# A change to a kernel

A Trainium2 kernel in raw Bass. Each change is traced through the code before it is run; then its result is given, and at the end why.

## The inputs

The reference program's inputs, by name, type and shape:

~~~text
x: float32 [4, 512, 128]
ctx_1024: float32 [4, 154, 128]
g_xattn: float32 [2]
g_ffn: float32 [2]
L0_xattn_Wq: float32 [128, 128]
L0_xattn_bq: float32 [128]
L0_xattn_Wk: float32 [128, 128]
L0_xattn_bk: float32 [128]
L0_xattn_Wv: float32 [128, 128]
L0_xattn_bv: float32 [128]
L0_xattn_Wo: float32 [128, 128]
L0_xattn_bo: float32 [128]
L0_ffn_w_gate: float32 [384, 128]
L0_ffn_w_up: float32 [384, 128]
L0_ffn_w_down: float32 [128, 384]
L1_xattn_Wq: float32 [128, 128]
L1_xattn_bq: float32 [128]
L1_xattn_Wk: float32 [128, 128]
L1_xattn_bk: float32 [128]
L1_xattn_Wv: float32 [128, 128]
L1_xattn_bv: float32 [128]
L1_xattn_Wo: float32 [128, 128]
L1_xattn_bo: float32 [128]
L1_ffn_wf: float32 [128, 128]
L1_ffn_uf: float32 [128, 128]
L1_ffn_bf: float32 [128]
L1_ffn_wi: float32 [128, 128]
L1_ffn_ui: float32 [128, 128]
L1_ffn_bi: float32 [128]
L1_ffn_wc: float32 [128, 128]
L1_ffn_uc: float32 [128, 128]
L1_ffn_bc: float32 [128]
L1_ffn_wo: float32 [128, 128]
L1_ffn_uo: float32 [128, 128]
L1_ffn_bo: float32 [128]
L1_ffn_in_c: float32 [128]
~~~

## The kernel

This version passes the check below. Parts that the changes do not touch are left out, as marked.

~~~python
from contextlib import ExitStack
import numpy as np
import concourse.bass as bass
from concourse import mybir
F32 = mybir.dt.float32
F32R = mybir.dt.float32r
I16 = mybir.dt.int16
U16 = mybir.dt.uint16
ALU = mybir.AluOpType
ACT = mybir.ActivationFunctionType
AX = mybir.AxisListType
P = 128
B, T, C = 4, 512, 128
TT = T // P
S = 154
H, D = 16, 8
G, J = 4, 4
NF = 3
TAIL0 = S - 32
OWN = P - TAIL0
SCALE = float(D) ** -0.5
EPS = 1e-5
NEG = -2.0 ** 126
QMAX = 32767.0
WMAX = 7.0
SMIN = 1e-12
NBLK = 36
PARTS = 4
SLOTS = 20
TILES = H + G
ROUNDS = 6
EARLY, LAST = 3, 13
PRING = 8
SRING = 2
MRING = 3
FRING = 7
WQ, WV, WO = 0, 1, 2
WL1 = 3
WF, UF, WI, UI, WC, UC, WOUT, UOUT = range(6, 14)
NW = 14
BQ, BF, BI, BC, INC, BK = 0, 2, 3, 4, 5, 6
NCOL = BK + 2 * G
RV, RO, RFO, RG = 0, 2, 4, 5
def max_units(layer):
    units = []
    for qt in range(TT):
        heads, keys = (J, P) if layer == 1 and qt == 0 else (J // 2, S)
        units += [(qt, h, heads, keys) for h in range(0, H, heads)]
    return units
UNITS = [max_units(0), max_units(1)]
def late(layer, b):
    return b == 0 or (layer == 1 and b == B - 1)
def units_at(layer, i, slot):
    n = len(UNITS[layer])
    share = lambda k: range(n * k // (EARLY + LAST), n * (k + 1) // (EARLY + LAST))
    taken = []
    if slot < LAST and 0 <= i + 1 < B:
        first = 0 if slot == 0 and late(layer, i + 1) else slot + EARLY
        taken += [(i + 1, u) for k in range(first, slot + EARLY + 1) for u in share(k)]
    if slot >= SLOTS - EARLY and i + 2 < B and not late(layer, i + 2):
        taken += [(i + 2, u) for u in share(slot - SLOTS + EARLY)]
    return taken
def units_before(n):
    return sum(len(UNITS[m // B]) for m in range(n))
PE_PLAN = [(1, "tail0", -1), (2, "tail1", -1), (4, "pre", 2), (6, "q", 2), (6, "round0", 0), (8, "wo", -1),
           (9, "round1", 0), (13, "round2", 0), (14, "top", 1), (15, "post", -1), (16, "state0", -1), (17, "step0", -1),
           (17, "round3", 0), (17, "state1", -1), (18, "step1", -1), (18, "state2", -1), (19, "step2", -1)]
ACT_PLAN = [(5, "pre", 2), (7, "q", 2), (14, "top", 1), (16, "post", -1), (17, "step0", -1), (18, "step1", -1),
            (19, "step2", -1)]
DVE_PLAN = [(0, "stat pre", 2), (3, "pre", 2), (3, "div0", -1), (4, "div1", -1), (5, "div2", -1), (6, "div3", -1),
            (7, "q", 2), (9, "wo", -1), (10, "stat post", -1), (13, "top", 1), (14, "post", -1), (16, "amax", -1),
            (19, "step", -1)]
MISC_USERS = ("wo", "pre", "q", "post", "top")
WEIGHTS_AT = (0, B, 3)
def planned(plan, layer, i, slot):
    for at, what, shift in plan:
        if at == slot and 0 <= i + shift < B and (i >= 0 or shift < 2) and (layer == 1 or not what.startswith(("step", "state"))) and (layer == 0 or what != "amax"):
            yield what, i + shift
def norm_order():
    order = []
    for layer in range(2):
        for i in range(-2, B + 1):
            order += [(kind, layer, b) for kind, b in (("pre", i + 2), ("post", i - 1)) if 0 <= b < B]
    return order
NORMS = norm_order()
norm_no = {name: k for k, name in enumerate(NORMS)}
def misc_plan():
    order = []
    for layer in range(2):
        order += [(what, layer, b) for b in range(2) for what in ("pre", "q")]
        for i in range(-1, B + 1):
            for slot in range(SLOTS):
                order += [(what, layer, b) for what, b in planned(PE_PLAN, layer, i, slot) if what in MISC_USERS]
                if (layer, i, slot) == WEIGHTS_AT:
                    order += [("w", 0), ("w", 1), ("w", 2)]
        if layer == 0:
            for k in range(5):
                order += [("gt", k), ("gb", k)]
    return order
def program(nc, x, w, wkr, ctxT, tailT, wffn, cols, rows, consts, out):
    with ExitStack() as ctx:
        def sb(name, shape, dt=F32):
            return ctx.enter_context(nc.sbuf_tensor("sb_" + name, shape, dt))
        def bank(name):
            return ctx.enter_context(nc.psum_tensor("ps_" + name, [P, 512], F32))
        def sem(name):
            return ctx.enter_context(nc.semaphore(name))
# ... lines 108 to 110 left out
        tail_sb = sb("tail", [P, B, P])
        wf_sb = sb("wf", [P, NBLK, 32])
        wabs = sb("wabs", [P, 3, NBLK])
        wkr_sb = sb("wkr", [P, 2, G, P])
        wfT = sb("wfT", [P, 9, C])
        cols_sb = sb("cols", [P, NCOL])
        lcols = sb("lcols", [P, 2 * G])
        hcols = sb("hcols", [P, NCOL])
        rows_sb = sb("rows", [P, 6, C])
        tg = sb("tg", [P, 4])
        bog = sb("bog", [P, 2, C])
        bvt = sb("bvt", [P, 2, C])
        consts_sb = sb("consts", [P, 3 * P + 35])
        ident = consts_sb[:, 0:P]
        cmask = consts_sb[:, P:3 * P + 32]
        own = consts_sb[:, 3 * P + 32:3 * P + 33]
        lowrow = consts_sb[:, 3 * P + 33:3 * P + 34]
        keyrow = consts_sb[:, 3 * P + 34:3 * P + 35]
        identr = sb("identr", [P, P], F32R)
        maskr = sb("maskr", [P, 2 * P + 32], F32R)
        maskM, maskT, maskE = maskr[:, 0:P], maskr[:, P:2 * P], maskr[:, 2 * P:2 * P + 32]
        ones = sb("ones", [P, P])
        stat6 = sb("stat6", [P, 4, TT, 6])
        mv = sb("mv", [P, 4, TT, 2])
# ... lines 135 to 140 left out
        KT = sb("KT", [P, B, G, P], F32R)
        V4 = sb("V4", [P, B, G, J, 32])
        VT = sb("VT", [P, B, G, 64])
        kf = sb("kf", [P, 2, 308])
        kh = sb("kh", [P, 2, 308], F32R)
# ... lines 146 to 150 left out
        amax = sb("amax", [P, 5, 12])
# ... lines 152 to 155 left out
        with ExitStack() as stretch:
            def sb_here(name, shape, dt=F32):
                return stretch.enter_context(nc.sbuf_tensor("sb_" + name, shape, dt))
# ... lines 159 to 172 left out
        with ExitStack() as stretch:
            def sb_here(name, shape, dt=F32):
                return stretch.enter_context(nc.sbuf_tensor("sb_" + name, shape, dt))
# ... lines 176 to 183 left out
        top = [bank(f"top{n}") for n in range(MRING)]
        pv = [bank(f"pv{n}") for n in range(2)]
        misc = bank("misc")
        fbank = score + top + pv
        ybank = score + pv
        kbank = score + top
        x_in = [sem(f"x_in{b}") for b in range(B)]
        w_in, small_in, k_in, tail_in, wl_in, wf_in = (
            sem(n) for n in ("w_in", "small_in", "k_in", "tail_in", "wl_in", "wf_in"))
        const_r = sem("const_r")
        gates = sem("gates")
        hcol_r, lcol_r = sem("hcol_r"), sem("lcol_r")
        bias_r = sem("bias_r")
        ones_r, half_r = sem("ones_r"), sem("half_r")
        q4_clear, kd_clear = sem("q4_clear"), sem("kd_clear")
# ... lines 199 to 201 left out
        kf_r, kh_r, k4_r = sem("kf_r"), sem("kh_r"), sem("k4_r")
# ... lines 203 to 243 left out
        def fill_misc(pe, name):
            if use[name] > 0:
                pe.wait_ge(*misc_read(misc_uses[use[name] - 1]))
        def weight(n):
            return wsb[:, n, :]
        @block.sync
        def _(sp):
            xd = x.rearrange("b (t p) c -> p b t c", p=P)
            sp.dma_start(xr[:, 0:TT, :], xd[:, 0]).then_inc(x_in[0], 16)
            sp.dma_start(wsb[:, 0:WL1, :], w[:, 0:WL1, :]).then_inc(w_in, 16)
            sp.dma_start(ctx_sb[:, :, :], ctxT).then_inc(k_in, 16)
            sp.dma_start(wkr_sb[:, :, :, :], wkr).then_inc(k_in, 16)
            sp.dma_start(tail_sb[:, :, :], tailT).then_inc(tail_in, 16)
            for b in range(1, B):
                sp.dma_start(xr[:, TT * b:TT * b + TT, :], xd[:, b]).then_inc(x_in[b], 16)
            sp.dma_start(wf_sb[:, :, :], wffn).then_inc(wf_in, 16)
            sp.dma_start(wsb[:, WL1:NW, :], w[:, WL1:NW, :]).then_inc(wl_in, 16)
            def queries(layer, b):
                n = B * layer + b
                sp.wait_ge(q4_clear, 3 * layer + min(b, 2) + 1)
                if n >= 3:
                    sp.wait_ge(score_r, TILES * (n - 2))
                for a, (src, ready) in enumerate(((qh, qh_r), (ql, ql_r), (qh, qh_r))):
                    sp.wait_ge(ready, n + 1)
                    sp.dma_start(Q4[n % 3][a:P:PARTS, :, :].bitcast(F32),
                                 src[:, n % 2, :].bitcast(F32)).then_inc(q_in[n % 3], 16)
            def tops(layer, b):
                n = B * layer + b
                sp.wait_ge(nmT_r, n + 1)
                for a in range(2):
                    sp.dma_start(Q4[n % 3][3 + PARTS * a:P:32, :, :].bitcast(F32),
                                 nmT[16 * a:16 * a + 16, n % 2, :].bitcast(F32)).then_inc(m_in[n % 3], 16)
            for layer in range(2):
                queries(layer, 0)
                queries(layer, 1)
                for i in range(-1, B + 1):
                    if 0 <= i and i + 2 < B:
                        queries(layer, i + 2)
                    if 0 <= i + 1 < B:
                        tops(layer, i + 1)
            od = out.rearrange("b (t p) c -> p b t c", p=P)
            for b in range(B):
                sp.wait_ge(out_r, b + 1)
                sp.dma_start(od[:, b], xr[:, TT * b:TT * b + TT, :]).then_inc(out_in, 16)
            sp.wait_ge(out_in, 16 * B)
        @block.gpsimd
        def _(pool):
            chained = [0]
            chain = ctx.enter_context(nc.semaphore("pool_chain"))
            def link(ins):
                chained[0] += 1
                ins.then_inc(chain, 1)
                pool.wait_ge(chain, chained[0])
            pool.memset(half[:, :], -0.5).then_inc(half_r, 1)
            def clear(layer):
                if layer == 1:
                    pool.wait_ge(o_r, B)
                    for b in range(3):
                        pool.memset(Q4[(B + b) % 3][:, :, :].bitcast(F32), 0.0).then_inc(q4_clear, 1)
                    pool.wait_ge(n3_r, B)
                for n in range(2):
                    pool.memset(Kd[n][:, :, :, :].bitcast(F32), 0.0).then_inc(kd_clear, 1)
            def keys_late():
                for g in range(G):
                    for part in range(2):
                        k = 2 * (G + g) + part
                        pool.wait_ge(kf_r, k + 1)
                        pool.wait_ge(kh_r, k + 1)
                        if k == 2 * G:
                            pool.wait_ge(score_r, TILES * B)
                        dst = K4[:, g, 2 * part:2 * part + 2, :].rearrange("p b s -> p (b s)")
                        pool.tensor_tensor(dst, kf[:, k % 2, :], kh[:, k % 2, :].bitcast(F32), ALU.subtract)\
                            .then_inc(k4_r, 1)
            def diagonal(layer, b):
                n = B * layer + b
                pool.wait_ge(top_r, units_before(n - 1))
                for j in range(J):
                    q = slice(32 * j, 32 * j + 32)
                    ins = pool.tensor_scalar(Kd[n % 2][q, :, j, :], K4[q, :, b, :].bitcast(F32), keyrow[q, 0:1], 1.0,
                                             ALU.mult, ALU.mult)
                    if j < J - 1:
                        link(ins)
                ins.then_inc(kd_r, 1)
                pool.wait_ge(kd_r, n + 1)
            def tail_keys(layer):
                pool.wait_ge(k4_r, 8 * layer + 8)
                for j in range(J):
                    q = slice(32 * j, 32 * j + 32)
                    ins = pool.tensor_copy(KT[q, :, :, 32 * j:32 * j + 32],
                                           K4[q, :, :, TAIL0:S].rearrange("p g b s -> p b g s"))
                    if j < J - 1:
                        link(ins)
                ins.then_inc(kt_r, 1)
                pool.wait_ge(kt_r, layer + 1)
# ... lines 338 to 353 left out
            def values(layer):
                V, E = V4, VT
                if layer == 1:
                    pool.wait_ge(pv_r, ROUNDS * B)
                pool.wait_ge(bias_r, 4)
                for t, bias, dst in ((0, rows_sb[:, RV + layer, :], V), (1, bvt[:, layer, :], E)):
                    pool.wait_ge(vf_r, 2 * layer + t + 1)
                    src = vf[:, t, :].rearrange("p (b g j d) -> p b g j d", b=B, g=G, j=J)
                    bias = bias.rearrange("p (g j d) -> p g j d", g=G, j=J)
                    for j in range(J):
                        for b in range(B):
                            if t == 0:
                                ins = pool.tensor_tensor(V[:, b, :, j, 16 * (j % 2):16 * (j % 2) + D], src[:, b, :, j, :],
                                                         bias[:, :, j, :], ALU.add)
                            else:
                                q = slice(32 * j, 32 * j + 32)
                                ins = pool.tensor_tensor(E[q, b, :, 16 * j:16 * j + D], src[q, b, :, j, :],
                                                         bias[q, :, j, :], ALU.add)
                                if (b, j) != (B - 1, J - 1):
                                    link(ins)
                    if t == 0:
                        link(ins)
                ins.then_inc(v_r, 1)
                pool.wait_ge(v_r, layer + 1)
# ... lines 378 to 389 left out
            def root(k):
                pool.wait_ge(mv_r, k + 1)
                pool.tensor_scalar(var[:, k % 4, :], mv[:, k % 4, :, 1], EPS, 1.0, ALU.add, ALU.mult).then_inc(var_r, 1)
                pool.wait_ge(var_r, k + 1)
                pool.tensor_tensor(rstd[:, k % 4, :], var[:, k % 4, :], half[:, :], ALU.pow).then_inc(rstd_r, 1)
# ... lines 395 to 419 left out
        def _(act):
            act.dma_start(consts_sb[:, :], consts).then_inc(small_in, 16)
            act.dma_start(cols_sb[:, :], cols).then_inc(small_in, 16)
            act.dma_start(rows_sb[:, :, :], rows.partition_broadcast(P)).then_inc(small_in, 16)
            act.wait_ge(small_in, 48)
            act.activation(tg[:, :], rows_sb[:, RG, 0:4], ACT.Tanh).then_inc(gates, 1)
            act.activation(hcols[:, :], cols_sb[:, :], ACT.Copy, scale=0.5).then_inc(hcol_r, 1)
            def copy_k(layer):
                for g in range(G):
                    for part in range(2):
                        k = 2 * (G * layer + g) + part
                        act.wait_ge(kmm, k + 1)
                        if k >= 2:
                            act.wait_ge(k4_r, k - 1)
                        col = G * layer + g
                        act.activation(kf[:, k % 2, :], kbank[k % len(kbank)][:, 0:308], ACT.Identity,
                                       bias=cols_sb[:, BK + col:BK + col + 1]).then_inc(kf_r, 1)
                        act.activation(kh[:, k % 2, :], kbank[k % len(kbank)][:, 0:308], ACT.Identity, bias=lcols[:, col:col + 1],
                                       scale=lowrow).then_inc(kh_r, 1)
            def copy_v(layer):
                for t in range(2):
                    act.wait_ge(vmm, 2 * layer + t + 1)
                    act.activation(vf[:, t, :], pv[t][:, :], ACT.Copy).then_inc(vf_r, 1)
            def diagonal(layer, b):
                n = B * layer + b
                act.wait_ge(k4_r, 8 * layer + 8)
                act.wait_ge(kd_clear, 2 * layer + n % 2 + 1)
                for j in range(J):
                    q = slice(32 * j, 32 * j + 32)
                    ins = act.activation(Kd[n % 2][q, :, j, :], K4[q, :, b, :].bitcast(F32), ACT.Copy, scale=keyrow[q, 0:1])
                ins.then_inc(kd_r, 1)
            def copy_normed(kind, layer, b):
                act.wait_ge(misc_full, use[kind, layer, b] + 1)
                if kind == "pre":
                    if (layer, b) != (0, 0):
                        act.wait_ge(qh_r, B * layer + b)
                    dst = xnT[:, :]
                else:
                    dst = pnT[:, b, :]
                    if layer == 1:
                        act.wait_ge(n16_r, B)
                act.activation(dst, misc[:, :], ACT.Copy).then_inc(xnT_r, 1)
            def copy_q(layer, b):
                n = B * layer + b
                act.wait_ge(misc_full, use["q", layer, b] + 1)
                if n >= 2:
                    act.wait_ge(q_in[(n - 2) % 3], 3 * 16 * ((n - 2) // 3 + 1))
                act.activation(qh[:, n % 2, :], misc[:, :], ACT.Identity,
                               bias=cols_sb[:, BQ + layer:BQ + layer + 1]).then_inc(qh_r, 1)
            def copy_top(layer, b):
                n = B * layer + b
                act.wait_ge(misc_full, use["top", layer, b] + 1)
                if n >= 2:
                    act.wait_ge(m_in[(n - 2) % 3], 2 * 16 * ((n - 2) // 3 + 1))
                act.activation(nmT[:, n % 2, :], misc[0:32, :], ACT.Copy).then_inc(nmT_r, 1)
            def exps(layer, b, t):
                k = TILES * (B * layer + b) + t
                act.wait_ge(score_r, k + 1)
                if k >= PRING:
                    m, old = divmod(k - PRING, TILES)
                    act.wait_ge(pv_r, ROUNDS * m + (old // 4 + 1 if old < H else ROUNDS))
                q0 = P if layer == 1 and t >= H else 0
                act.activation(pr[:, k % PRING, q0:T], score[k % SRING][:, q0:T], ACT.Exp, scale=SCALE).then_inc(exp_r, 1)
            def gate_of(b, k):
                act.wait_ge(gmm, 3 * b + k + 1)
                if b > 0:
                    act.wait_ge(c_r, b + 2)
                bias = (hcols[:, BF:BF + 1], hcols[:, BI:BI + 1], cols_sb[:, BC:BC + 1])[k]
                act.activation(gt[:, k, :], top[k][:, :], ACT.Tanh, bias=bias, scale=(0.5, 0.5, 1.0)[k]).then_inc(gt_r, 1)
            copy_normed("pre", 0, 0)
            copy_q(0, 0)
            act.wait_ge(lcol_r, 1)
            copy_k(0)
            for layer in range(2):
                if layer == 1:
                    diagonal(1, 0)
                    diagonal(1, 1)
                for b in range(1 - layer, 2):
                    copy_normed("pre", layer, b)
                    copy_q(layer, b)
                if layer == 0:
                    diagonal(0, 0)
                    copy_v(0)
                    diagonal(0, 1)
                    act.activation(identr[:, :], ident[:, :], ACT.Copy).then_inc(const_r, 1)
                    act.activation(maskr[:, :], cmask[:, :], ACT.Copy).then_inc(const_r, 1)
                for i in range(-1, B + 1):
                    for slot in range(SLOTS):
                        if 0 <= i < B and slot < TILES:
                            exps(layer, i, slot)
                        for what, b in planned(ACT_PLAN, layer, i, slot):
                            if what in ("pre", "post"):
# ... lines 512 to 523 left out
                if layer == 0:
                    for t in range(24):
                        act.wait_ge(fmm, t + 1)
                        dst = gf if t < 12 else uf
                        act.activation(dst[:, t % 12 // 3, t % 3, :], fbank[t % FRING][:, :], ACT.Copy).then_inc(fev, 1)
                        if t >= 20:
                            c = t - 20
# ... lines 531 to 548 left out
            for b in range(B):
                act.wait_ge(ymm, b + 1)
                act.activation(yt[:, b, :, :], ybank[b][:, :], ACT.Tanh).then_inc(y_r, 1)
        @block.tensor
        def _(pe):
            def keys(layer):
                for g in range(G):
                    for part in range(2):
                        k = 2 * (G * layer + g) + part
                        if k >= len(kbank):
                            pe.wait_ge(kh_r, k - len(kbank) + 1)
                        pe.matmul(kbank[k % len(kbank)][:, 0:308], wkr_sb[:, layer, g, :],
                                  ctx_sb[:, 2 * part:2 * part + 2, :], start=True, stop=True).then_inc(kmm, 1)
            def values(layer):
                pe.wait_ge(tail_in, 16)
                pe.wait_ge(w_in if layer == 0 else wl_in, 16)
                for t in range(2):
                    for b in range(B):
                        keys = (ctx_sb[:, b, 0:P], tail_sb[:, b, :])[t]
                        ins = pe.matmul(pv[t][:, P * b:P * b + P], keys, weight(WL1 * layer + WV), start=True, stop=True)
                    ins.then_inc(vmm, 1)
            def turn_normed(kind, layer, b):
                k = norm_no[kind, layer, b]
                pe.wait_ge(xn_r, k + 1)
                fill_misc(pe, (kind, layer, b))
                for t in range(TT):
                    ins = pe.transpose(misc[:, P * t:P * t + P], xn[:, kind == "post", t, :], ident[:, :])
                ins.then_inc(misc_full, 1)
            def project_q(layer, b):
                pe.wait_ge(xnT_r, norm_no["pre", layer, b] + 1)
                fill_misc(pe, ("q", layer, b))
                pe.matmul(misc[:, :], weight(WL1 * layer + WQ), xnT[:, :], start=True, stop=True).then_inc(misc_full, 1)
# ... lines 581 to 603 left out
            def turn_top(layer, b):
                n = B * layer + b
                pe.wait_ge(nms_r, n + 1)
                fill_misc(pe, ("top", layer, b))
                for t in range(TT):
                    ins = pe.transpose(misc[0:32, P * t:P * t + P],
                                       nms[:, t, :, :, :].rearrange("p a j g -> p (a j g)").bitcast(F32), ident[:, :])
                ins.then_inc(misc_full, 1)
# ... lines 612 to 653 left out
            def project_out(layer, b):
                n = B * layer + b
                pe.wait_ge(oT_r, n + 1)
                fill_misc(pe, ("wo", layer, b))
                for t in range(TT):
                    ins = pe.matmul(misc[:, P * t:P * t + P], oT[:, P * t:P * t + P], weight(WL1 * layer + WO),
                                    start=True, stop=True)
                ins.then_inc(misc_full, 1)
            def state(b, k):
                if k == 0:
                    pe.wait_ge(c_r, b + 2)
                    pe.wait_ge(top_red, units_before(min(B + b + 3, 2 * B)))
                if b > 0:
                    pe.wait_ge(gt_r, 3 * b - 2 + k)
                pe.matmul(top[k][:, :], weight((UF, UI, UC)[k]), cst[:, :], start=True, stop=False, skip_group_check=True)
            def step(b, k):
                if k == 0:
                    pe.wait_ge(xnT_r, norm_no["post", 1, b] + 1)
                pe.matmul(top[k][:, :], weight((WF, WI, WC)[k]), pnT[:, b, :], start=False, stop=True,
                          skip_group_check=True).then_inc(gmm, 1)
            def outputs_x(b):
                if b == 0:
                    pe.wait_ge(exp_r, 2 * TILES * B)
                if b == 2:
                    pe.wait_ge(pvx, 2 * 2 * B)
                pe.matmul(ybank[b][:, :], ones[0:1, :], rows_sb[0:1, RFO:RFO + 1, :].to_broadcast([1, TT, C]),
                          start=True, stop=False, skip_group_check=True)
                for t in range(TT):
                    pe.matmul(ybank[b][:, P * t:P * t + P], pnT[:, b, P * t:P * t + P], weight(WOUT),
                              start=False, stop=False, skip_group_check=True)
            def turn_weights():
                pe.wait_ge(wq_r, 1)
                for k in range(3):
                    fill_misc(pe, ("w", k))
                    for m in range(4 * k, min(4 * k + 4, 9)):
                        blk = wf_sb[:, 4 * m:4 * m + 4, :].rearrange("p a c -> p (a c)")
                        ins = pe.transpose(misc[:, P * (m % 4):P * (m % 4) + P], blk, ident[:, :])
                    ins.then_inc(misc_full, 1)
            def global_top(k):
                pe.wait_ge(amx_r, k + 1)
                fill_misc(pe, ("gt", k))
                pe.transpose(misc[0:1, 0:P], amx[:, k:k + 1], ident[:, :]).then_inc(misc_full, 1)
                pe.wait_ge(gtop_r, k + 1)
                fill_misc(pe, ("gb", k))
                pe.matmul(misc[:, 0:1], ones[0:1, :], gtop[0:1, k:k + 1], start=True, stop=True).then_inc(misc_full, 1)
            pe.wait_ge(small_in, 48)
            turn_normed("pre", 0, 0)
            pe.wait_ge(w_in, 16)
            project_q(0, 0)
            pe.wait_ge(k_in, 32)
            keys(0)
            for b in range(1, 2):
                turn_normed("pre", 0, b)
                project_q(0, b)
            values(0)
            for layer in range(2):
                for i in range(-1, B + 1):
                    for slot in range(SLOTS):
                        if 0 <= i < B and slot < TILES:
                            scores(layer, i, slot)
# ... lines 714 to 736 left out
                if layer == 0:
# ... lines 738 to 759 left out
                    for c in range(B):
                        pe.wait_ge(xod_r if c % 2 else xo_r, c // 2 + 1)
                        if c == 0:
                            pe.wait_ge(kh_r, 4 * G)
                        for t in range(TT):
                            for m in range(NF):
# ... lines 766 to 784 left out
        def _(dve):
            chained = [0]
            chain = ctx.enter_context(nc.semaphore("chain"))
            def link(ins):
                chained[0] += 1
                ins.then_inc(chain, 1)
                dve.wait_ge(chain, chained[0])
            def keys():
                for g in range(G):
                    for part in range(2):
                        k = 2 * g + part
                        dve.wait_ge(kf_r, k + 1)
                        dve.wait_ge(kh_r, k + 1)
                        dst = K4[:, g, 2 * part:2 * part + 2, :].rearrange("p b s -> p (b s)")
                        dve.tensor_tensor(dst, kf[:, k % 2, :], kh[:, k % 2, :].bitcast(F32), ALU.subtract)\
                           .then_inc(k4_r, 1)
            def weights():
                dve.wait_ge(wf_in, 16)
                link(dve.tensor_reduce(wabs[:, 0, :], wf_sb[:, :, :], AX.X, ALU.max, apply_absolute_value=True))
                link(dve.tensor_scalar(wabs[:, 1, :], wabs[:, 0, :], 1.0 / WMAX, SMIN, ALU.mult, ALU.max))
                link(dve.reciprocal(wabs[:, 2, :], wabs[:, 1, :]))
                wide = [P, NBLK, 32]
                link(dve.tensor_tensor(wn16[:, :, :], wf_sb[:, :, :],
                                       wabs[:, 2, :].unsqueeze(2).to_broadcast(wide), ALU.mult))
                link(dve.tensor_scalar(wn16[:, :, :], wn16[:, :, :], WMAX, -WMAX - 1.0, ALU.min, ALU.max))
                dve.tensor_tensor(wf_sb[:, :, :], wn16[:, :, :],
                                  wabs[:, 1, :].unsqueeze(2).to_broadcast(wide), ALU.mult).then_inc(wq_r, 1)
            def norm_stats(kind, layer, b):
                k = norm_no[kind, layer, b]
                if (kind, layer) == ("pre", 0):
                    dve.wait_ge(x_in[b], 16)
                elif kind == "pre":
                    dve.wait_ge(x2_r, b + 1)
                else:
                    dve.wait_ge(res_r, B * layer + b + 1)
                for t in range(TT):
                    ins = dve.bn_stats(stat6[:, k % 4, t, :], xr[:, TT * b + t, :])
                link(ins)
                for t in range(TT):
                    ins = dve.bn_aggr(mv[:, k % 4, t, :], stat6[:, k % 4, t, :])
                ins.then_inc(mv_r, 1)
            def norm(kind, layer, b):
                k = norm_no[kind, layer, b]
                dve.wait_ge(mv_r, k + 1)
                dve.wait_ge(rstd_r, k + 1)
                if B * layer + b > 0:
                    dve.wait_ge(xnT_r, norm_no[kind, (B * layer + b - 1) // B, (b - 1) % B] + 1)
                for t in range(TT):
                    ins = dve.tensor_scalar(xn[:, kind == "post", t, :], xr[:, TT * b + t, :], mv[:, k % 4, t, 0:1],
                                            rstd[:, k % 4, t:t + 1], ALU.subtract, ALU.mult)
                ins.then_inc(xn_r, 1)
            def normed_max(b):
                dve.wait_ge(xn_r, norm_no["post", 0, b] + 1)
                dve.tensor_reduce(amax[:, 0, b:b + 1], xn[:, 1, :, :], AX.XY, ALU.max,
                                  apply_absolute_value=True).then_inc(am_r, 1)
            def q_low(layer, b):
                n = B * layer + b
                dve.wait_ge(qh_r, n + 1)
                if n >= 2:
                    dve.wait_ge(q_in[(n - 2) % 3], 3 * 16 * ((n - 2) // 3 + 1))
                dve.scalar_tensor_tensor(out=ql[:, n % 2, :], in0=misc[:, :],
                                         scalar=cols_sb[:, BQ + layer:BQ + layer + 1],
                                         in1=qh[:, n % 2, :].bitcast(F32), op0=ALU.add,
                                         op1=ALU.subtract).then_inc(ql_r, 1)
            def take_top(layer, b, u):
                k = units_before(B * layer + b) + u
                qt, h0, heads, keys = UNITS[layer][u]
                dve.wait_ge(top_r, k + 1)
                dve.tensor_reduce(nm[:, qt, h0:h0 + heads],
                                  top[k % MRING][:, 0:keys * heads].rearrange("p (h k) -> p h k", h=heads),
                                  AX.X, ALU.max, negate=True).then_inc(top_red, 1)
            def split_top(layer, b):
                n = B * layer + b
                dve.wait_ge(top_red, units_before(n + 1))
                src = nm[:, :, :].rearrange("p t (g j) -> p t j g", g=G)
                part = [nms[:, :, a, :, :] for a in range(2)]
                if n > 0:
                    dve.wait_ge(nmT_r, n)
                dve.tensor_copy(part[0], src).then_inc(nmh_r, 1)
                dve.wait_ge(nmh_r, n + 1)
                dve.tensor_tensor(part[1], src, part[0].bitcast(F32), ALU.subtract).then_inc(nms_r, 1)
            def divide(layer, b, part):
                n = B * layer + b
                if part < 2:
                    dve.wait_ge(pv_r, ROUNDS * n + 5 + part)
                    dve.transpose(oq[:, part, :, :, :].rearrange("p k e r -> p (k e r)"), pv[part][:, :]).then_inc(pvx, 1)
                elif part == 2:
                    dve.wait_ge(pvx, 2 * n + 2)
                    link(dve.reciprocal(orc[:, :, :, :].rearrange("p a k e -> p (a k) e"),
                                        oq[:, :, :, :, D].rearrange("p a k e -> p (a k) e")))
                    for a in range(2):
                        ins = dve.tensor_tensor(oc[:, :, a, :, :], oq[:, a, :, :, 0:D],
                                                orc[:, a, :, :].unsqueeze(3).to_broadcast([P, T // 32, 2, D]), ALU.mult)
                    ins.then_inc(oc_r, 1)
                else:
                    dve.wait_ge(oc_r, n + 1)
                    if n > 0:
                        dve.wait_ge(misc_full, use["wo", (n - 1) // B, (n - 1) % B] + 1)
                    dve.transpose(oT[:, :], oc[:, :, :, :, :].rearrange("p k a e d -> p (k a e d)")).then_inc(oT_r, 1)
            def residual(layer, b):
                n = B * layer + b
                dve.wait_ge(misc_full, use["wo", layer, b] + 1)
                dve.wait_ge(xg_r, n + 1)
                dve.scalar_tensor_tensor(out=xr[:, TT * b:TT * b + TT, :].rearrange("p t c -> p (t c)"),
                                         in0=misc[:, :], scalar=tg[:, layer:layer + 1],
                                         in1=xg[:, n % 2, :, :].rearrange("p t c -> p (t c)"),
                                         op0=ALU.mult, op1=ALU.add).then_inc(res_r, 1)
# ... lines 892 to 903 left out
            def part_max(k, n_parts):
                dve.wait_ge(am_r, am_count[k])
                dve.tensor_reduce(amx[:, k:k + 1], amax[:, k, 0:n_parts], AX.X, ALU.max).then_inc(amx_r, 1)
            def full_max(k):
                dve.wait_ge(misc_full, use["gt", k] + 1)
                dve.tensor_reduce(gtop[0:1, k:k + 1], misc[0:1, 0:P], AX.X, ALU.max).then_inc(gtop_r, 1)
            def factors(src, to, constant, aps):
                while True:
                    first, second = constant, aps[0] if aps else None
                    constant, aps = (aps[1] if len(aps) > 1 else None), aps[2:]
                    ins = dve.tensor_scalar(to, src, first, second, ALU.mult, *((ALU.mult,) if second is not None else ()))
                    if constant is None:
                        return ins
                    link(ins)
                    src = to
            def scale_of(k, raw=1.0, aps=()):
                dve.wait_ge(gtop_r, k + 1)
                dve.wait_ge(misc_full, use["gb", k] + 1)
                factors(misc[:, 0:1], sc[:, k, 0:1], raw, aps).then_inc(smax_r, 1)
                dve.wait_ge(smax_r, k + 1)
                link(dve.tensor_scalar(sc[:, k, 1:2], sc[:, k, 0:1], 1.0 / QMAX, SMIN, ALU.mult, ALU.max))
                link(dve.reciprocal(sc[:, k, 2:3], sc[:, k, 1:2]))
                src, constant = (sc[:, k, 1:2], 0.5) if k == 1 else (sc[:, k, 2:3], raw)
                factors(src, sc[:, k, 3:4], constant, aps).then_inc(sc_r, 1)
                dve.wait_ge(sc_r, k + 1)
            def ffn():
                flat = lambda t, c: t[:, c, :, :].rearrange("p m t -> p (m t)")
                def whole_max(k, c, src):
                    dve.tensor_reduce(amax[:, k, c:c + 1], flat(src, c), AX.X, ALU.max,
                                      apply_absolute_value=True).then_inc(am_r, 1)
                def absmax(k, t, src):
                    dve.wait_ge(fev, t + 1)
                    dve.tensor_reduce(amax[:, k, t % 12:t % 12 + 1], src[:, t % 12 // 3, t % 3, :], AX.X, ALU.max,
                                      apply_absolute_value=True).then_inc(am_r, 1)
# ... lines 938 to 990 left out
                        dve.tensor_scalar(flat(gf, c), flat(g16, c), sc[:, 4, 1:2], None, ALU.mult).then_inc(xod_r, 1)
                for c in range(B):
                    dve.wait_ge(dmm, c + 1)
                    xc = xr[:, TT * c:TT * c + TT, :].rearrange("p t c -> p (t c)")
                    dve.scalar_tensor_tensor(out=xc, in0=fbank[c][:, :], scalar=tg[:, 2:3], in1=xc,
                                             op0=ALU.mult, op1=ALU.add).then_inc(x2_r, 1)
                    if c < 2:
                        norm_stats("pre", 1, c)
                        norm("pre", 1, c)
                    if c == 2:
                        q_low(1, 0)
                q_low(1, 1)
            am_count = {0: 4, 1: 16, 2: 28, 3: 32, 4: 36}
# ... lines 1004 to 1007 left out
            norm("pre", 0, 0)
            dve.wait_ge(small_in, 48)
            dve.tensor_scalar(lcols[:, :], cols_sb[:, BK:BK + 2 * G], lowrow, None, ALU.mult).then_inc(lcol_r, 1)
            dve.wait_ge(gates, 1)
            for n in range(2):
                dve.tensor_scalar(bog[:, n, :], rows_sb[:, RO + n, :], tg[:, n:n + 1], None, ALU.mult).then_inc(bias_r, 1)
            for n in range(2):
                dve.tensor_scalar(bvt[:, n, :], rows_sb[:, RV + n, :], own[:, 0:1], None, ALU.mult).then_inc(bias_r, 1)
            norm_stats("pre", 0, 1)
            q_low(0, 0)
            keys()
            norm("pre", 0, 1)
            q_low(0, 1)
            for layer in range(2):
                for i in range(-1, B + 1):
                    for slot in range(SLOTS):
                        for b, u in units_at(layer, i, slot):
                            take_top(layer, b, u)
                        for what, b in planned(DVE_PLAN, layer, i, slot):
                            if what.startswith("stat"):
                                norm_stats(what[5:], layer, b)
                            elif what.startswith("div"):
                                divide(layer, b, int(what[3]))
                            elif what == "wo":
                                residual(layer, b)
                            elif what in ("pre", "post"):
                                norm(what, layer, b)
# ... lines 1035 to 1042 left out
                        if layer == 0 and i == B - 1 and slot == 16:
                            weights()
                    if layer == 0 and i == B - 1:
                        dve.tensor_scalar(cst[:, :].rearrange("p (t c) -> p t c", c=P),
                                          ones[:, :].unsqueeze(1).to_broadcast([P, TT, P]),
                                          cols_sb[:, INC:INC + 1], 2.0, ALU.mult, ALU.mult).then_inc(c_r, 1)
                        dve.wait_ge(wl_in, 16)
                        for wu in (UF, UI, UC, UOUT):
                            ins = dve.tensor_scalar(wsb[:, wu, :], wsb[:, wu, :], 0.5, None, ALU.mult)
                        ins.then_inc(c_r, 1)
                if layer == 0:
                    ffn()
            for b in range(B):
# ... lines 1056 to 1058 left out
                dve.scalar_tensor_tensor(out=xb, in0=yb, scalar=tg[:, 3:4], in1=xb,
                                         op0=ALU.mult, op1=ALU.add).then_inc(out_r, 1)
_WEIGHTS = ["L0_xattn_Wq", "L0_xattn_Wv", "L0_xattn_Wo", "L1_xattn_Wq", "L1_xattn_Wv", "L1_xattn_Wo",
            "L1_ffn_wf", "L1_ffn_uf", "L1_ffn_wi", "L1_ffn_ui", "L1_ffn_wc", "L1_ffn_uc", "L1_ffn_wo",
            "L1_ffn_uo"]
def constants():
    a = np.arange(P)
    ident = np.eye(P)
    top = np.where(a[None, :] > a[:, None], NEG, 0.0)
    main = np.where(a[:, None] > a[None, :], NEG, 0.0)
    tail = np.where((a % 32)[:, None] > np.arange(32)[None, :] + OWN, NEG, 0.0)
    own = (a % 32 >= OWN)[:, None]
    low = (a % PARTS == 2)[:, None]
    key = (a % PARTS < 3)[:, None]
    return np.concatenate([ident, top, main, tail, own, low, key], axis=1).astype(np.float32)
def kernel(**inputs):
    import concourse.bacc as bacc
    from concourse.bass_utils import run_bass_kernel_spmd
    order = np.arange(C).reshape(G, J, D).transpose(1, 2, 0).reshape(-1)
    turned = []
    for name in _WEIGHTS:
        t = np.asarray(inputs[name]).T
        turned.append(t[:, order] if name.endswith("Wq") else t)
    wkr = np.zeros((C, 2, G, J, 32), np.float32)
    bkr = np.ones((J, 32, 2, G), np.float32)
    for n in range(2):
        wk = np.asarray(inputs[f"L{n}_xattn_Wk"]).T.reshape(C, G, J, D)
        bk = np.asarray(inputs[f"L{n}_xattn_bk"]).reshape(G, J, D)
        for part in range(3):
            wkr[:, n, :, :, part::PARTS] = wk
            bkr[:, part::PARTS, n, :] = bk.transpose(1, 2, 0)
    ctx = np.asarray(inputs["ctx_1024"]).transpose(2, 0, 1)
    tail = np.zeros((C, B, 4, 32), np.float32)
    tail[:, :, :, OWN:] = ctx[:, :, None, P:]
    wffn = [np.asarray(inputs[f"L0_ffn_w_{n}"]).reshape(NF, P, C).transpose(1, 0, 2).reshape(P, -1) for n in ("gate", "up")]
    wffn.append(np.asarray(inputs["L0_ffn_w_down"]))
    cols = [np.asarray(inputs[f"{n}"])[order] for n in ("L0_xattn_bq", "L1_xattn_bq")]
    cols += [np.asarray(inputs[f"L1_ffn_{n}"]) for n in ("bf", "bi", "bc", "in_c")]
    gates = np.zeros(C, np.float32)
    gates[0:2], gates[2:4] = inputs["g_xattn"], inputs["g_ffn"]
    rows = [np.asarray(inputs[n]) for n in ("L0_xattn_bv", "L1_xattn_bv", "L0_xattn_bo", "L1_xattn_bo", "L1_ffn_bo")]
    arrays = {
        "x": np.asarray(inputs["x"]),
        "w": np.stack(turned, axis=1),
        "wkr": wkr.reshape(C, 2, G, P),
        "ctxT": ctx,
        "tailT": tail.reshape(C, B, P),
        "wffn": np.concatenate(wffn, axis=1).reshape(P, NBLK, 32),
        "cols": np.concatenate([np.stack(cols, axis=1), bkr.reshape(P, 2 * G)], axis=1),
        "rows": np.stack(rows + [gates], axis=0),
        "consts": constants(),
    }
    arrays = {k: np.ascontiguousarray(v) for k, v in arrays.items()}
    nc = bacc.Bacc("TRN2", target_bir_lowering=False, num_devices=1)
    args = [nc.dram_tensor(k, v.shape, F32, kind="ExternalInput").ap() for k, v in arrays.items()]
    out = nc.dram_tensor("out", (B, T, C), F32, kind="ExternalOutput").ap()
    program(nc, *args, out)
    result = run_bass_kernel_spmd(nc, [arrays], core_ids=[0])
    return result.results[0]["out"]
~~~

## The check

Each version is built for the chip and then run in the instruction-level simulator with its race detector on. The run must end, and the outputs must be finite and agree with the reference within bounds. A version can fail by a data race, a semaphore race, a deadlock, NaN or inf, wrong values, a read of memory that it has not written, or a refusal by the build. The simulator fills memory that was never written with NaN and refuses most reads of bytes that still belong to an earlier tile.

## Change 1, to the kernel above

~~~diff
--- before.py
+++ after.py
@@ -72,9 +72,11 @@
             (19, "step", -1)]
 MISC_USERS = ("wo", "pre", "q", "post", "top")
 WEIGHTS_AT = (0, B, 3)
+def ahead(layer):
+    return 1 + layer
 def planned(plan, layer, i, slot):
     for at, what, shift in plan:
-        if at == slot and 0 <= i + shift < B and (i >= 0 or shift < 2) and (layer == 1 or not what.startswith(("step", "state"))) and (layer == 0 or what != "amax"):
+        if at == slot and i + shift in range(ahead(layer) if shift == 2 else 0, B) and (layer == 1 or not what.startswith(("step", "state"))) and (layer == 0 or what != "amax"):
             yield what, i + shift
 def norm_order():
     order = []
@@ -87,7 +89,7 @@
 def misc_plan():
     order = []
     for layer in range(2):
-        order += [(what, layer, b) for b in range(2) for what in ("pre", "q")]
+        order += [(what, layer, b) for b in range(ahead(layer)) for what in ("pre", "q")]
         for i in range(-1, B + 1):
             for slot in range(SLOTS):
                 order += [(what, layer, b) for what, b in planned(PE_PLAN, layer, i, slot) if what in MISC_USERS]
@@ -97,7 +99,7 @@
             for k in range(5):
                 order += [("gt", k), ("gb", k)]
     return order
-def program(nc, x, w, wkr, ctxT, tailT, wffn, cols, rows, consts, out):
+def program(nc, x, w, wkr, ctxT, tailT, wffn, cols, rows, consts, masks, out):
     with ExitStack() as ctx:
         def sb(name, shape, dt=F32):
             return ctx.enter_context(nc.sbuf_tensor("sb_" + name, shape, dt))
@@ -120,12 +122,12 @@
         tg = sb("tg", [P, 4])
         bog = sb("bog", [P, 2, C])
         bvt = sb("bvt", [P, 2, C])
-        consts_sb = sb("consts", [P, 3 * P + 35])
+        consts_sb = sb("consts", [P, P + 3])
         ident = consts_sb[:, 0:P]
-        cmask = consts_sb[:, P:3 * P + 32]
-        own = consts_sb[:, 3 * P + 32:3 * P + 33]
-        lowrow = consts_sb[:, 3 * P + 33:3 * P + 34]
-        keyrow = consts_sb[:, 3 * P + 34:3 * P + 35]
+        own = consts_sb[:, P:P + 1]
+        lowrow = consts_sb[:, P + 1:P + 2]
+        keyrow = consts_sb[:, P + 2:P + 3]
+        cmask = sb("cmask", [P, 2 * P + 32])
         identr = sb("identr", [P, P], F32R)
         maskr = sb("maskr", [P, 2 * P + 32], F32R)
         maskM, maskT, maskE = maskr[:, 0:P], maskr[:, P:2 * P], maskr[:, 2 * P:2 * P + 32]
@@ -188,8 +190,8 @@
         ybank = score + pv
         kbank = score + top
         x_in = [sem(f"x_in{b}") for b in range(B)]
-        w_in, small_in, k_in, tail_in, wl_in, wf_in = (
-            sem(n) for n in ("w_in", "small_in", "k_in", "tail_in", "wl_in", "wf_in"))
+        w_in, small_in, k_in, tail_in, wl_in, wf_in, mask_in = (
+            sem(n) for n in ("w_in", "small_in", "k_in", "tail_in", "wl_in", "wf_in", "mask_in"))
         const_r = sem("const_r")
         gates = sem("gates")
         hcol_r, lcol_r = sem("hcol_r"), sem("lcol_r")
@@ -252,12 +254,14 @@
             sp.dma_start(xr[:, 0:TT, :], xd[:, 0]).then_inc(x_in[0], 16)
             sp.dma_start(wsb[:, 0:WL1, :], w[:, 0:WL1, :]).then_inc(w_in, 16)
             sp.dma_start(ctx_sb[:, :, :], ctxT).then_inc(k_in, 16)
-            sp.dma_start(wkr_sb[:, :, :, :], wkr).then_inc(k_in, 16)
+            sp.dma_start(wkr_sb[:, 0, :, :], wkr[:, 0]).then_inc(k_in, 16)
             sp.dma_start(tail_sb[:, :, :], tailT).then_inc(tail_in, 16)
             for b in range(1, B):
                 sp.dma_start(xr[:, TT * b:TT * b + TT, :], xd[:, b]).then_inc(x_in[b], 16)
             sp.dma_start(wf_sb[:, :, :], wffn).then_inc(wf_in, 16)
             sp.dma_start(wsb[:, WL1:NW, :], w[:, WL1:NW, :]).then_inc(wl_in, 16)
+            sp.dma_start(wkr_sb[:, 1, :, :], wkr[:, 1]).then_inc(wl_in, 16)
+            sp.dma_start(cmask[:, :], masks).then_inc(mask_in, 16)
             def queries(layer, b):
                 n = B * layer + b
                 sp.wait_ge(q4_clear, 3 * layer + min(b, 2) + 1)
@@ -274,10 +278,10 @@
                     sp.dma_start(Q4[n % 3][3 + PARTS * a:P:32, :, :].bitcast(F32),
                                  nmT[16 * a:16 * a + 16, n % 2, :].bitcast(F32)).then_inc(m_in[n % 3], 16)
             for layer in range(2):
-                queries(layer, 0)
-                queries(layer, 1)
+                for b in range(ahead(layer)):
+                    queries(layer, b)
                 for i in range(-1, B + 1):
-                    if 0 <= i and i + 2 < B:
+                    if ahead(layer) <= i + 2 < B:
                         queries(layer, i + 2)
                     if 0 <= i + 1 < B:
                         tops(layer, i + 1)
@@ -307,7 +311,7 @@
                 for g in range(G):
                     for part in range(2):
                         k = 2 * (G + g) + part
-                        pool.wait_ge(kf_r, k + 1)
+                        pool.wait_ge(kf_r, k - 2 * G + 1)
                         pool.wait_ge(kh_r, k + 1)
                         if k == 2 * G:
                             pool.wait_ge(score_r, TILES * B)
@@ -432,8 +436,9 @@
                         if k >= 2:
                             act.wait_ge(k4_r, k - 1)
                         col = G * layer + g
-                        act.activation(kf[:, k % 2, :], kbank[k % len(kbank)][:, 0:308], ACT.Identity,
-                                       bias=cols_sb[:, BK + col:BK + col + 1]).then_inc(kf_r, 1)
+                        if layer == 1:
+                            act.activation(kf[:, k % 2, :], kbank[k % len(kbank)][:, 0:308], ACT.Identity,
+                                           bias=cols_sb[:, BK + col:BK + col + 1]).then_inc(kf_r, 1)
                         act.activation(kh[:, k % 2, :], kbank[k % len(kbank)][:, 0:308], ACT.Identity, bias=lcols[:, col:col + 1],
                                        scale=lowrow).then_inc(kh_r, 1)
             def copy_v(layer):
@@ -494,14 +499,15 @@
                 if layer == 1:
                     diagonal(1, 0)
                     diagonal(1, 1)
-                for b in range(1 - layer, 2):
-                    copy_normed("pre", layer, b)
-                    copy_q(layer, b)
+                    for b in range(ahead(1)):
+                        copy_normed("pre", 1, b)
+                        copy_q(1, b)
                 if layer == 0:
                     diagonal(0, 0)
                     copy_v(0)
                     diagonal(0, 1)
                     act.activation(identr[:, :], ident[:, :], ACT.Copy).then_inc(const_r, 1)
+                    act.wait_ge(mask_in, 16)
                     act.activation(maskr[:, :], cmask[:, :], ACT.Copy).then_inc(const_r, 1)
                 for i in range(-1, B + 1):
                     for slot in range(SLOTS):
@@ -552,16 +558,18 @@
         @block.tensor
         def _(pe):
             def keys(layer):
+                if layer == 1:
+                    pe.wait_ge(wl_in, 32)
                 for g in range(G):
                     for part in range(2):
                         k = 2 * (G * layer + g) + part
                         if k >= len(kbank):
-                            pe.wait_ge(kh_r, k - len(kbank) + 1)
+                            pe.wait_ge(k4_r if layer == 0 else kh_r, k - len(kbank) + 1)
                         pe.matmul(kbank[k % len(kbank)][:, 0:308], wkr_sb[:, layer, g, :],
                                   ctx_sb[:, 2 * part:2 * part + 2, :], start=True, stop=True).then_inc(kmm, 1)
             def values(layer):
                 pe.wait_ge(tail_in, 16)
-                pe.wait_ge(w_in if layer == 0 else wl_in, 16)
+                pe.wait_ge(*((w_in, 16) if layer == 0 else (wl_in, 32)))
                 for t in range(2):
                     for b in range(B):
                         keys = (ctx_sb[:, b, 0:P], tail_sb[:, b, :])[t]
@@ -702,9 +710,6 @@
             project_q(0, 0)
             pe.wait_ge(k_in, 32)
             keys(0)
-            for b in range(1, 2):
-                turn_normed("pre", 0, b)
-                project_q(0, b)
             values(0)
             for layer in range(2):
                 for i in range(-1, B + 1):
@@ -793,11 +798,12 @@
                 for g in range(G):
                     for part in range(2):
                         k = 2 * g + part
-                        dve.wait_ge(kf_r, k + 1)
                         dve.wait_ge(kh_r, k + 1)
                         dst = K4[:, g, 2 * part:2 * part + 2, :].rearrange("p b s -> p (b s)")
-                        dve.tensor_tensor(dst, kf[:, k % 2, :], kh[:, k % 2, :].bitcast(F32), ALU.subtract)\
-                           .then_inc(k4_r, 1)
+                        dve.scalar_tensor_tensor(out=dst, in0=kbank[k % len(kbank)][:, 0:308],
+                                                 scalar=cols_sb[:, BK + g:BK + g + 1],
+                                                 in1=kh[:, k % 2, :].bitcast(F32), op0=ALU.add,
+                                                 op1=ALU.subtract).then_inc(k4_r, 1)
             def weights():
                 dve.wait_ge(wf_in, 16)
                 link(dve.tensor_reduce(wabs[:, 0, :], wf_sb[:, :, :], AX.X, ALU.max, apply_absolute_value=True))
@@ -994,7 +1000,7 @@
                     xc = xr[:, TT * c:TT * c + TT, :].rearrange("p t c -> p (t c)")
                     dve.scalar_tensor_tensor(out=xc, in0=fbank[c][:, :], scalar=tg[:, 2:3], in1=xc,
                                              op0=ALU.mult, op1=ALU.add).then_inc(x2_r, 1)
-                    if c < 2:
+                    if c < ahead(1):
                         norm_stats("pre", 1, c)
                         norm("pre", 1, c)
                     if c == 2:
@@ -1016,8 +1022,6 @@
             norm_stats("pre", 0, 1)
             q_low(0, 0)
             keys()
-            norm("pre", 0, 1)
-            q_low(0, 1)
             for layer in range(2):
                 for i in range(-1, B + 1):
                     for slot in range(SLOTS):
@@ -1025,7 +1029,8 @@
                             take_top(layer, b, u)
                         for what, b in planned(DVE_PLAN, layer, i, slot):
                             if what.startswith("stat"):
-                                norm_stats(what[5:], layer, b)
+                                if (what, b) != ("stat pre", 1):
+                                    norm_stats(what[5:], layer, b)
                             elif what.startswith("div"):
                                 divide(layer, b, int(what[3]))
                             elif what == "wo":
@@ -1046,7 +1051,7 @@
                         dve.tensor_scalar(cst[:, :].rearrange("p (t c) -> p t c", c=P),
                                           ones[:, :].unsqueeze(1).to_broadcast([P, TT, P]),
                                           cols_sb[:, INC:INC + 1], 2.0, ALU.mult, ALU.mult).then_inc(c_r, 1)
-                        dve.wait_ge(wl_in, 16)
+                        dve.wait_ge(wl_in, 32)
                         for wu in (UF, UI, UC, UOUT):
                             ins = dve.tensor_scalar(wsb[:, wu, :], wsb[:, wu, :], 0.5, None, ALU.mult)
                         ins.then_inc(c_r, 1)
@@ -1070,7 +1075,7 @@
     own = (a % 32 >= OWN)[:, None]
     low = (a % PARTS == 2)[:, None]
     key = (a % PARTS < 3)[:, None]
-    return np.concatenate([ident, top, main, tail, own, low, key], axis=1).astype(np.float32)
+    return tuple(np.concatenate(parts, axis=1).astype(np.float32) for parts in ((ident, own, low, key), (top, main, tail)))
 def kernel(**inputs):
     import concourse.bacc as bacc
     from concourse.bass_utils import run_bass_kernel_spmd
@@ -1106,7 +1111,8 @@
         "wffn": np.concatenate(wffn, axis=1).reshape(P, NBLK, 32),
         "cols": np.concatenate([np.stack(cols, axis=1), bkr.reshape(P, 2 * G)], axis=1),
         "rows": np.stack(rows + [gates], axis=0),
-        "consts": constants(),
+        "consts": constants()[0],
+        "masks": constants()[1],
     }
     arrays = {k: np.ascontiguousarray(v) for k, v in arrays.items()}
     nc = bacc.Bacc("TRN2", target_bir_lowering=False, num_devices=1)
~~~

### Trace

1. Hunks in order.
- `ahead(layer)` gives 1, 2. `planned` takes shift-2 work from b = `ahead(layer)` on.
- `misc_plan` shortens its opening list.
- `program` gains `masks`. `consts_sb` is split into `consts_sb` [128,131] and `cmask` [128,288].
- New semaphore `mask_in`.
- The `wkr` load is split: half 0 on `k_in`, half 1 on `wl_in`. `cmask` is loaded last.
- SP: `queries(0,1)` moves into i = -1.
- Pool: the `kf_r` count is rebased.
- ACT: `kf` is copied only in layer 1, the b = 1 prologue of layer 0 goes, and a `mask_in` wait is added.
- PE: `keys` gets new waits, `values` waits `wl_in` 32, and the b = 1 turn and projection leave the prologue.
- DVE: `keys` reads PSUM; norm and q_low of b = 1 leave the prologue; stat pre 1 is skipped in the loop; one `wl_in` wait is raised.
- Host: two constant arrays.

2. Plan values. In layer 0 at i = -1, shift 2 gives b = 1, which is in `range(1,4)`. So PE gets pre at slot 4 and q at slot 6, ACT gets 5 and 7, DVE gets stat 0, pre 3 and q 7. At i = 0 b = 2, at i = 1 b = 3, at i = 2 b = 4 is out. In layer 1, i = -1 gives 1, outside `range(2,4)`; i = 0 gives 2. That equals the old condition. Shifts 0, 1 and -1 keep 0..3. Each of b = 1's steps therefore happens once: statistics in the prologue, with `("stat pre", 1)` skipped in the loop, and the rest in the loop.

3. Does the `misc` numbering still match? Old layer 0 order: pre0, q0, pre1, q1, then top0 at slot 14. New: pre0, q0 from the list, then pre1 (slot 4), q1 (slot 6), top0 (slot 14). The order is identical, so every `use` index is unchanged. `misc_read` is partly left out, but it receives the same sequence of names. PE's dispatch of the plan is left out too.

4. Norm sequence for b = 1. `norm_no` of pre0 and pre1 is 0 and 1, unchanged. DVE slot 3 waits `mv_r` 2, `rstd_r` 2 and `xnT_r` 1, the last after PE has transposed `xn[0]`. PE slot 4 waits `xn_r` 2. ACT slot 5 waits `misc_full` and `qh_r` 1, so `project_q(0,0)` has finished with `xnT`. PE slot 6 waits `xnT_r` 2; ACT slot 7 raises `qh_r` to 2; DVE slot 7 waits that and raises `ql_r` to 2. No overwritten buffer lacks its wait.

5. Can i = -1 lock up? SP does `queries(0,0)`, then `queries(0,1)` waiting `qh_r` and `ql_r` 2, then `tops(0,0)` waiting `nmT_r` 1. Unit work of slots 0..13 needs, of the Q4 buffers, only Q4[0], already sent by `queries(0,0)`. DVE at slot 3 has before it only reductions of units that PE issues by slot 3; PE at slot 4 waits for that DVE norm. ACT has no exps at i = -1. Top0 comes at slots 13 and 14, after q1. Units of b = 1 begin at slot 17 (`slot >= SLOTS - EARLY`), when Q4[1] depends only on slot 7 work. No cycle appears; the unit bodies in `scores_for_top` are left out.

6. Key production in layer 0. `len(kbank)` is 2 + 3 = 5.
- k = 0: PE writes bank 0 and raises `kmm` to 1. ACT writes `kh[0]`, `kh_r` 1. DVE waits `kh_r` 1, reads bank 0 and `kh[0]`, `k4_r` 1.
- k = 2: ACT waits `k4_r` 1 before overwriting `kh[0]`.
- k = 5: PE waits `k4_r` 1, so both ACT's read (DVE waited on it) and DVE's read of bank 0 are over.
- k = 7: PE waits `k4_r` 3 for bank 2, last read as k = 2.

While DVE reads bank k, ACT may read bank k+1 and PE may write others up to k+4: different banks. The Trainium skill's PSUM page makes a shared bank and quadrant of two engines an error; here every same-bank pair is ordered by `kmm`, `kh_r` or `k4_r`.

7. Who next writes those banks? Bank 7 % 5 = 2 is `top[0]`, now read by DVE after `kh_r` 8. The old `kh_r` no longer covers that read. A unit needs `Kd`, whose ACT `diagonal` does `act.wait_ge(k4_r, 8 * layer + 8)` before `kd_r`; `const_r` is raised later still on the same ACT queue. Either signal implies `k4_r` 8. The exact waits in the scoring code are left out, but the operands need these producers. The question closes on that `k4_r` wait.

8. Legality of the new `scalar_tensor_tensor`. One PSUM tensor input (`kbank`), one SBUF tensor (`kh`), a pointer scalar from `cols_sb`, an SBUF output of 308 elements. The Trainium skill allows a VectorE instruction one PSUM tensor input, and this has one. Both operands start at partition 0. `cols_sb` is ready: DVE waited `small_in` 48 before. The value is (k + bias) - kh, the same two operations as before in fp32.

9. Are the prologue waits cyclic? DVE reaches `keys()` after `q_low(0,0)`, which needs `qh_r` 1, raised before ACT's `copy_k(0)`. `lcol_r` is raised earlier on DVE. PE needs `k4_r` at k = 5 and ACT at k = 2, both served by DVE with no other dependence. It advances.

10. `kf` counts. Layer 0 never raises `kf_r` now. DVE `keys` no longer waits for it. Pool, k = 8: `k - 2 * G + 1` is 1; k = 15: 8, the total. In layer 1, ACT overwrites `kf[0]` at k = 10 after `k4_r` 9. PE keeps `kh_r` there: k = 13 waits 9, and ACT issues the kf copy before the kh copy of the same bank on its FIFO queue. The fill guard `kh_r, 4 * G` = 16 still equals 8 + 8.

11. Loads. `k_in` gets ctx and wkr half 0: 32, waited in full. `wl_in` gets two DMAs: 32. The Trainium skill warns on DMA that partial counts with two transfers on one semaphore say nothing, so 16 would be unsafe; `keys(1)`, `values(1)` and the DVE scaling all wait 32. Unseen waits cannot be judged. Half 1 of `wkr_sb` is first read in `keys(1)`, after its wait.

12. Constants. Columns: ident 0..127, own 128, low 129, key 130; host tuple `(ident, own, low, key)` agrees. Masks: 128 + 128 + 32 = 288, order top, main, tail kept. ACT waits `mask_in` 16 before reading `cmask`; SP issues that load before any wait. The argument order of `arrays` matches `program`. 131 + 288 = 419 columns: no growth.

13. Layer 1 remains: ACT copies b = 0 and 1 after the diagonals as before, `ffn` uses c < 2, `queries` runs 0 and 1, then 2 and 3. Nothing shifts.

14. Weighing. No fault found. The riskiest new access is DVE's read of `kbank`, closed by PE's `k4_r if layer == 0` wait and the diagonal's `k4_r` wait. The residual risk lies in left-out scoring lines and any unseen `wl_in` wait. The forecast is that the version passes.

Verdict before the run: it passes the check (chance of passing: 88 in 100).

### Result

The version passed the check.

## Why change 1 passed

A near version deadlocked:

~~~text
DeadlockException: Deadlock detected!
simulate(): machine quiescent with 63 timeline(s) still parked — deadlock:
  core 0 I-1319: parked on SemWait { wait: SyncWait { sync_type: semaphore, id: 104, ant_name: Some("w_in"), wait_mode: sem_ge_imm, wait_value: Some(32), wait_reg: None }, receive_overhead_ns: 29 }
  core 0 I-210: parked on SemWait { wait: SyncWait { sync_type: semaphore, id: 130, ant_name: Some("vf_r"), wait_mode: sem_ge_imm, wait_value: Some(1), wait_reg: None }, receive_overhead_ns: 35 }
[cut]
~~~

From that version to this one:

~~~diff
--- before.py
+++ after.py
@@ -570,5 +570,5 @@
             def values(layer):
                 pe.wait_ge(tail_in, 16)
-                pe.wait_ge(w_in if layer == 0 else wl_in, 32)
+                pe.wait_ge(*((w_in, 16) if layer == 0 else (wl_in, 32)))
                 for t in range(2):
                     for b in range(B):
~~~

The code decides it: a `wait_ge` passes only if the increments on its own semaphore reach the value.

Change 1 gives `wl_in` two loads, `wsb[:, WL1:NW, :]` and `wkr_sb[:, 1, :, :]`, 16 each, so 32 means both landed. `w_in` keeps one printed load, `wsb[:, 0:WL1, :]`, and tops out at 16. PE's `values` serves both layers, and `pe.wait_ge(*((w_in, 16) if layer == 0 else (wl_in, 32)))` pairs each semaphore with its own total.

The near version waited for 32 on either. Its message shows I-1319 parked on `w_in` at 32, which only that line asks for. PE then never raises `vmm` for layer 0, so ACT's `copy_v(0)` cannot raise `vf_r`. I-210, parked on `vf_r` at 1, fits Pool's `values(0)`, likely.

The other waits on `wl_in`, the new `pe.wait_ge(wl_in, 32)` in `keys` and the raised `dve.wait_ge(wl_in, 32)`, match the two loads. 16 there would be unsafe: the DMA page says increments of two transfers in flight can mix.

DVE's new read of `kbank` stays ordered by PE's `k4_r if layer == 0 else kh_r` within the key loop, and after it, likely, by `act.wait_ge(k4_r, 8 * layer + 8)` before the diagonal; PE's own scoring waits are left out.

On a chip. No chip run of this version is shown, and a pass in the simulator leaves that open.

The trace in hindsight. The forecast was right. Step 11 came closest: it counts `wl_in` to 32 and finds the printed waits on it equal to that. It never counts `w_in`, whose single 16 is what the near version broke on, so the decisive pairing in `values` was closed for layer 1 only. Steps 6 and 7 rightly close the PSUM reuse.

Step 5 says "Unit work of slots 0..13"; with `slot < LAST` and LAST 13, units of b = 0 run in slots 0 to 12. The conclusion stands.

Steps 3, 5, 7 and 11 leaned in part on left-out lines (`misc_read`, the scoring bodies, unseen waits). The pass settles those doubts for the simulator run only.

To carry over. When a load is split so that one semaphore gets a second DMA, recount the total of every semaphore that a shared wait may choose, and check that each branch asks for exactly its own total.
